# A change to a kernel

A Trainium2 kernel in Tile. Each change is traced through the code before it is run; then its result is given, and at the end why.

## The inputs

From the reference program:

~~~python
kernel_name = 'mk_cond_seq_d2_seqx_r4_11c476'
~~~

The reference program's inputs, by name, type and shape:

~~~text
x: float32 [64, 64, 256]
cond_1024: float32 [64, 256]
mask_BxSxSx11_ik0: int32 [64, 64, 64, 11]
L0_cond_W_self: float32 [256, 512]
L0_cond_b_self: float32 [256]
L0_cond_w_bias: float32 [11]
L0_cond_b_bias: float32 []
L0_cond_Wq: float32 [2, 256, 256]
L0_cond_bq: float32 [2, 256]
L0_cond_Wk: float32 [2, 256, 256]
L0_cond_bk: float32 [2, 256]
L0_cond_Wout: float32 [2, 16, 16, 256]
L0_cond_bout: float32 [2, 256]
L1_cond_Wqkv: float32 [256, 768]
L1_cond_bqkv: float32 [768]
L1_cond_Wproj: float32 [256, 256]
L1_cond_bproj: float32 [256]
L1_cond_W1: float32 [256, 1024]
L1_cond_b1: float32 [1024]
L1_cond_W2: float32 [1024, 256]
L1_cond_b2: float32 [256]
L1_cond_Wt: float32 [256, 1536]
L1_cond_bt: float32 [1536]
L1_cond_g1: float32 [256]
L1_cond_be1: float32 [256]
L1_cond_g2: float32 [256]
L1_cond_be2: float32 [256]
~~~

## The kernel

This version passes the check below.

~~~python
from contextlib import ExitStack
import concourse.bass as bass
import concourse.tile as tile
from concourse import mybir
from concourse.bass import ds, ts
from concourse.masks import make_identity
from concourse._compat import with_exitstack
F32 = mybir.dt.float32
I32 = mybir.dt.int32
AF = mybir.ActivationFunctionType
ALU = mybir.AluOpType
AX = mybir.AxisListType
PSUM = bass.MemoryType.PSUM
DRAM = bass.MemoryType.DRAM
P = 128
B, N, D = 64, 64, 256
H, HD = 16, 16
M = 20
L = 11
MLP = 1024
GB = 8
GT = GB * N
NG = B // GB
NT = GT // P
NEG = -9000000000000000.0
EPS = 1e-5
SCALE = 0.25
_COLS = [
    ("b_self", 2), ("bq0", 2), ("bq1", 2), ("bk0", 2), ("bk1", 2),
    ("bq", 2), ("bk", 2), ("bv", 2), ("bproj", 2), ("b1", 8), ("b2", 2), ("bt", 12),
    ("g1", 2), ("be1", 2), ("g2", 2), ("be2", 2),
]
COL = {}
NCOL = 0
for _n, _c in _COLS:
    COL[_n] = NCOL
    NCOL += _c
@with_exitstack
def graph_attention_then_dit_block(
    ctx: ExitStack,
    tc: tile.TileContext,
    x: bass.AP,
    x_t: bass.AP,
    cond: bass.AP,
    adj: bass.AP,
    adj_t: bass.AP,
    vecs: bass.AP,
    w_self: bass.AP,
    w_bias: bass.AP,
    b_bias: bass.AP,
    wq: bass.AP,
    wk: bass.AP,
    wout: bass.AP,
    bout: bass.AP,
    wqkv: bass.AP,
    wproj: bass.AP,
    w1: bass.AP,
    w2: bass.AP,
    wt: bass.AP,
    out: bass.AP,
):
    nc = tc.nc
    ctx.enter_context(tc.manual_schedule())
    const = ctx.enter_context(tc.tile_pool(name="const", bufs=1))
    wpool = ctx.enter_context(tc.tile_pool(name="weights", bufs=1))
    gp = ctx.enter_context(tc.tile_pool(name="group", bufs=1))
    two = ctx.enter_context(tc.tile_pool(name="two", bufs=2))
    small = ctx.enter_context(tc.tile_pool(name="small", bufs=2))
    dram = ctx.enter_context(tc.tile_pool(name="scratch", bufs=2, space=DRAM))
    ps = ctx.enter_context(tc.tile_pool(name="ps", bufs=1, space=PSUM))
    def unit(name):
        return gp.tile([P, 512], F32, tag="u", name=name, bufs=8)
    turn = [0]
    ring = [4]
    def bank(name):
        turn[0] = (turn[0] + 1) % ring[0]
        return ps.tile([P, 512], F32, tag=f"s{turn[0]}", name=name)
    def pair(which, name):
        return ps.tile([P, 2, 512], F32, tag=which, name=name)
    class Group:
        pass
    groups = [Group() for _ in range(NG)]
    def load_x(g):
        G = groups[g]
        G.x = two.tile([P, NT, D], F32, tag="x_g", name="x_g")
        nc.sync.dma_start(G.x, x[ts(g, GT), :].rearrange("(j p) f -> p j f", p=P))
    def load_xT(g):
        G = groups[g]
        G.xT = gp.tile([P, 2, GT], F32, tag="xT", name="xT")
        nc.sync.dma_start(G.xT, x_t[:, ts(g, GT)].rearrange("(c p) t -> p c t", p=P))
    def load_adj(g):
        G = groups[g]
        G.adj = []
        for src in (adj[ts(g, GT), 0 : M * L], adj_t[ts(g, GT), :]):
            a_d = two.tile([P, NT, M * L], I32, tag="a_d", name="a_d")
            nc.sync.dma_start(a_d, src.rearrange("(j p) c -> p j c", p=P))
            G.adj.append(a_d)
    def load_w(name, src, k, n, eng):
        t = wpool.tile([P, k, n], F32, tag=name, name=name)
        eng.dma_start(t, src.rearrange("(k p) n -> p k n", p=P))
        return t
    w_self_sb = load_w("w_self", w_self[0:D], 2, D, nc.scalar)
    load_xT(0)
    vec = const.tile([P, NCOL], F32, name="vec")
    nc.scalar.dma_start(vec, vecs)
    cond_sb = unit("cond_sb")
    nc.sync.dma_start(cond_sb[0:B, 0:D], cond)
    load_x(0)
    w_self_q = unit("w_self_q").rearrange("p (k n) -> p k n", k=2)
    nc.scalar.dma_start(w_self_q, w_self[D : 2 * D].rearrange("(k p) n -> p k n", p=P))
    load_adj(0)
    wb = const.tile([P, L], F32, name="wb")
    nc.gpsimd.dma_start(wb, w_bias.partition_broadcast(P))
    bb = const.tile([P, 1], F32, name="bb")
    nc.gpsimd.dma_start(bb, b_bias.partition_broadcast(P))
    bout_sb = const.tile([4 * M, 2 * D], F32, name="bout_sb")
    nc.gpsimd.dma_start(bout_sb, bout.partition_broadcast(4 * M))
    wk_sb = [load_w(f"wk{d}", wk[d], 2, D, nc.scalar) for d in range(2)]
    wout_sb = load_w("wout", wout, 2, 2 * D, nc.scalar)
    wq_sb = [load_w(f"wq{d}", wq[d], 2, D, nc.scalar) for d in range(2)]
    def col(name, c):
        return vec[:, COL[name] + c : COL[name] + c + 1]
    ident = const.tile([P, P], F32, name="ident")
    make_identity(nc, ident)
    hmask = const.tile([P, 8], F32, name="hmask")
    nc.gpsimd.memset(hmask, SCALE)
    nc.gpsimd.affine_select(
        out=hmask, in_=hmask, pattern=[[-HD, 8]], compare_op=ALU.is_ge, fill=0.0, base=0, channel_multiplier=1
    )
    nc.gpsimd.affine_select(
        out=hmask, in_=hmask, pattern=[[HD, 8]], compare_op=ALU.is_ge, fill=0.0, base=HD - 1, channel_multiplier=-1
    )
    hmask4 = const.tile([P, 4], F32, name="hmask4")
    nc.gpsimd.tensor_tensor(hmask4, hmask[:, 0:4], hmask[:, 4:8], ALU.add)
    mhalf = const.tile([P, 2], F32, name="mhalf")
    nc.gpsimd.memset(mhalf, -0.5)
    vblk = const.tile([6 * M, GB, 3, 6 * HD], F32, name="vblk")
    nc.gpsimd.memset(vblk, 0.0)
    v1 = [const.tile([P, 2, 2, 8, 2, HD], F32, name=f"v1_{i}") for i in range(2)]
    for t in v1:
        nc.gpsimd.memset(t, 0.0)
    siluT = const.tile([P, 2, B], F32, name="siluT")
    qwT = const.tile([P, 2, B], F32, name="qwT")
    gate = const.tile([P, 4, B], F32, name="gate")
    amp1 = const.tile([P, 2, B], F32, name="amp1")
    off1 = const.tile([P, 2, B], F32, name="off1")
    amp2 = const.tile([P, 2, B], F32, name="amp2")
    off2 = const.tile([P, 2, B], F32, name="off2")
    def conditioning_of_self():
        pc = bank("pc")
        for c in range(2):
            nc.tensor.transpose(pc[:, ts(c, B)], cond_sb[0:B, ts(c, P)], ident[0:B, 0:B])
        condT = unit("condT")[:, 0 : 2 * B].rearrange("p (c b) -> p c b", c=2)
        nc.vector.tensor_copy(condT, pc[:, 0 : 2 * B].rearrange("p (c b) -> p c b", c=2))
        nc.scalar.activation(siluT, condT, AF.Silu)
        pq = bank("pqw")
        for c in range(2):
            for k in range(2):
                nc.tensor.matmul(
                    pq[:, ts(c, B)], w_self_q[:, k, ts(c, P)], condT[:, k, :], start=(k == 0), stop=(k == 1)
                )
        nc.vector.tensor_copy(qwT, pq[:, 0 : 2 * B].rearrange("p (c b) -> p c b", c=2))
    tp_of = {}
    def time_projection(t):
        wt_sb = unit("wt_sb").rearrange("p (k n) -> p k n", k=2)
        nc.sync.dma_start(wt_sb, wt[:, ts(t, 2 * P)].rearrange("(k p) n -> p k n", p=P))
        pt = bank("pt")
        for c in range(2):
            for k in range(2):
                nc.tensor.matmul(pt[:, ts(c, B)], wt_sb[:, k, ts(c, P)], siluT[:, k, :], start=(k == 0), stop=(k == 1))
        if t % 3 == 2:
            dst = gate[:, ts(t // 3, 2), :]
        else:
            dst = unit("tp")[:, 0 : 2 * B].rearrange("p (c b) -> p c b", c=2)
        c0 = COL["bt"] + 2 * t
        nc.vector.tensor_tensor(
            dst, pt[:, 0 : 2 * B].rearrange("p (c b) -> p c b", c=2),
            vec[:, c0 : c0 + 2].unsqueeze(2).to_broadcast([P, 2, B]), ALU.add,
        )
        tp_of[t] = dst
        if t % 3 == 1:
            amp, off, g_, be_ = ((amp1, off1, "g1", "be1"), (amp2, off2, "g2", "be2"))[t // 3]
            shift, scale = tp_of[t - 1], tp_of[t]
            for c in range(2):
                nc.vector.tensor_scalar(amp[:, c, :], scale[:, c, :], 1.0, col(g_, c), ALU.add, ALU.mult)
                nc.vector.tensor_scalar(off[:, c, :], scale[:, c, :], 1.0, col(be_, c), ALU.add, ALU.mult)
                nc.vector.tensor_tensor(off[:, c, :], off[:, c, :], shift[:, c, :], ALU.add)
    def nonzero_rows(g):
        G = groups[g]
        rs = small.tile([P, NT], F32, tag="rs", name="rs", bufs=1)
        nc.vector.tensor_reduce(rs, G.x, AX.X, ALU.add)
        G.nzb = gp.tile([P, GT], F32, tag="nzb", name="nzb")
        if g == 0:
            nzw = unit("nzw").rearrange("p (j n) -> p j n", j=NT)
            nc.vector.tensor_scalar(nzw, rs.unsqueeze(2).to_broadcast([P, NT, P]), 0.0, None, ALU.not_equal)
            pz = bank("pz")
            for j in range(NT):
                nc.tensor.matmul(pz[:, ts(j, P)], nzw[:, j, :], ident, start=True, stop=True)
            nc.scalar.copy(G.nzb, pz)
            return
        nz = small.tile([P, NT], F32, tag="nz", name="nz", bufs=1)
        nc.vector.tensor_scalar(nz, rs, 0.0, None, ALU.not_equal)
        nzd = dram.tile([GT], F32, tag="nzd", name="nzd")
        nc.sync.dma_start(nzd.rearrange("(j p) -> p j", p=P), nz)
        nc.sync.dma_start(G.nzb, nzd.partition_broadcast(P))
    def self_features(g, c):
        G = groups[g]
        if c == 0:
            G.sfT = two.tile([P, 2, GT], F32, tag="sfT", name="sfT")
            G.kv = gp.tile([P, 2, GB * M], F32, tag="kv", name="kv")
        tq = gp.tile([P, GT], F32, tag="tq", name="tq")
        nc.gpsimd.tensor_tensor(
            tq.rearrange("p (b n) -> p b n", n=N), G.nzb.rearrange("p (b n) -> p b n", n=N),
            qwT[:, c, ts(g, GB)].unsqueeze(2).to_broadcast([P, GB, N]), ALU.mult,
        )
        pf = bank("pf")
        for k in range(2):
            nc.tensor.matmul(pf, w_self_sb[:, k, ts(c, P)], G.xT[:, k, :], start=(k == 0), stop=(k == 1))
        nc.vector.scalar_tensor_tensor(G.sfT[:, c, :], pf, col("b_self", c), tq, ALU.add, ALU.add)
        nc.gpsimd.tensor_copy(
            G.kv[:, c, :].rearrange("p (b m) -> p b m", m=M),
            G.sfT[:, c, :].rearrange("p (b n) -> p b n", n=N)[:, :, 0:M],
        )
    def mask_step(g, i):
        G = groups[g]
        rows = NT * M
        d, what = divmod(i, 3)
        if i == 0:
            G.cnt = small.tile([P, 2 * rows], F32, tag="cnt", name="cnt", bufs=1)
            G.vb = small.tile([P, 2 * rows], F32, tag="vb", name="vb", bufs=1)
        a3 = G.adj[d].rearrange("p j (m l) -> p (j m) l", l=L) if d < 2 else None
        if d < 2 and what == 0:
            nc.vector.tensor_reduce(G.cnt[:, ts(d, rows)], a3, AX.X, ALU.add)
        elif d < 2 and what == 1:
            nc.vector.tensor_tensor(a3.bitcast(F32), a3, wb.unsqueeze(1).to_broadcast([P, rows, L]), ALU.mult)
        elif d < 2:
            nc.vector.tensor_reduce(G.vb[:, ts(d, rows)], a3.bitcast(F32), AX.X, ALU.add)
        else:
            G.keep = small.tile([P, 2, NT, M], F32, tag="keep", name="keep")
            keep_f = G.keep.rearrange("p d j m -> p (d j m)")
            nc.vector.tensor_scalar(keep_f, G.cnt, 0.0, None, ALU.is_gt)
            G.term = small.tile([P, 2, NT, M], F32, tag="term", name="term")
            term_f = G.term.rearrange("p d j m -> p (d j m)")
            nc.vector.tensor_scalar(term_f, keep_f, -1.0, -NEG, ALU.add, ALU.mult)
            nc.vector.scalar_tensor_tensor(term_f, G.vb, bb, term_f, ALU.add, ALU.add)
    def graph_v(g, h2):
        G = groups[g]
        if h2 == 0:
            G.vd = dram.tile([GB * M, 2 * D], F32, tag="vd", name="vd")
        pv = bank("pv")
        for k in range(2):
            nc.tensor.matmul(
                pv[0 : 4 * M, :], G.kv[:, k, ts(h2, 4 * M)], wout_sb[:, k, :], start=(k == 0), stop=(k == 1)
            )
        v_sb = small.tile([4 * M, 2 * D], F32, tag="v_sb", name="v_sb")
        nc.vector.tensor_tensor(v_sb, pv[0 : 4 * M, :], bout_sb, ALU.add)
        nc.sync.dma_start(G.vd[ts(h2, 4 * M), :], v_sb)
    def graph_v_spread(g):
        src = groups[g].vd.rearrange("(b m) (d f) -> d m b f", m=M, d=2)
        for r in range(3):
            n = (6 if r == 0 else 5) * HD
            first = 0 if r == 0 else (6 + 5 * (r - 1)) * HD
            for d in range(2):
                nc.sync.dma_start(vblk[ds((2 * r + d) * M, M), :, r, 0:n], src[d][:, :, ds(first, n)])
    def graph_k(g, d):
        G = groups[g]
        if d == 0:
            G.kT = gp.tile([P, NT, 2, 2, 2 * M], F32, tag="kT", name="kT")
        pk = bank("pk")
        for c in range(2):
            for k in range(2):
                nc.tensor.matmul(
                    pk[:, ts(c, GB * M)], wk_sb[d][:, k, ts(c, P)], G.kv[:, k, :], start=(k == 0), stop=(k == 1)
                )
        for c in range(2):
            nc.scalar.activation(
                G.kT[:, :, d, c, :], pk[:, ts(c, GB * M)].rearrange("p (j r) -> p j r", j=NT), AF.Identity,
                bias=col(f"bk{d}", c),
            )
    def graph_q(g, d, c):
        G = groups[g]
        if d == 0 and c == 0:
            G.qT = gp.tile([P, 2, 2, GT], F32, tag="qT", name="qT")
        pq = bank("pqT")
        for k in range(2):
            nc.tensor.matmul(pq, wq_sb[d][:, k, ts(c, P)], G.sfT[:, k, :], start=(k == 0), stop=(k == 1))
        nc.scalar.activation(G.qT[:, d, c, :], pq, AF.Identity, bias=col(f"bq{d}", c))
    class Tile:
        pass
    def graph_keys(g, j):
        G = groups[g]
        G.kblk = getattr(G, "kblk", {})
        kblk = G.kblk[j] = two.tile([P, 2, 2, 2, 4 * M], F32, tag="kblk", name="kblk")
        nc.gpsimd.tensor_tensor(
            kblk.rearrange("p d c s (h m) -> p (d c s) h m", h=4),
            G.kT[:, j].rearrange("p d c (s m) -> p (d c s) m", s=2).unsqueeze(2).to_broadcast([P, 8, 4, M]),
            hmask4.unsqueeze(1).unsqueeze(3).to_broadcast([P, 8, 4, M]), ALU.mult,
        )
    def graph_scores(g, j, which):
        G = groups[g]
        t = Tile()
        t.g, t.j = g, j
        t.pa = pair(which, "pa")
        kblk = G.kblk[j]
        for d in range(2):
            for c in range(2):
                for r in range(2):
                    for s in range(2):
                        nc.tensor.matmul(
                            t.pa[ts(s, N), r, ds((2 * d + c) * 4 * M, 4 * M)],
                            G.qT[ts(r, 64), d, c, ds(j * P + s * N, N)],
                            kblk[ts(r, 64), d, c, s, :], start=True, stop=True,
                        )
        return t
    def graph_masked(t):
        G, j = groups[t.g], t.j
        t.w = two.tile([P, H, 2, M], F32, tag="w", name="w")
        for d in range(2):
            nc.vector.tensor_tensor(
                t.w[:, :, d, :].rearrange("p (r h) m -> p r h m", r=2),
                t.pa[:, :, ts(d, 8 * M)].rearrange("p r (h m) -> p r h m", h=8),
                G.keep[:, d, j, :].unsqueeze(1).unsqueeze(1).to_broadcast([P, 2, 8, M]), ALU.mult,
            )
        nc.gpsimd.tensor_tensor(t.w, t.w, G.term[:, :, j, :].unsqueeze(1).to_broadcast([P, H, 2, M]), ALU.add)
    def graph_exp(t):
        wf = t.w.rearrange("p h d m -> p (h d) m")
        mx = small.tile([P, 2 * H], F32, tag="mx", name="mx")
        nc.vector.tensor_reduce(mx, wf, AX.X, ALU.max)
        nc.vector.tensor_tensor(wf, wf, mx.unsqueeze(2).to_broadcast([P, 2 * H, M]), ALU.subtract)
        nc.scalar.activation(wf, wf, AF.Exp)
    def graph_normal(t):
        wf = t.w.rearrange("p h d m -> p (h d) m")
        sm = small.tile([P, 2 * H], F32, tag="sm", name="sm")
        nc.vector.tensor_reduce(sm, wf, AX.X, ALU.add)
        nc.vector.reciprocal(sm, sm)
        nc.gpsimd.tensor_tensor(wf, wf, sm.unsqueeze(2).to_broadcast([P, 2 * H, M]), ALU.mult)
    def graph_turned(t):
        wT = t.wT = gp.tile([6 * M, 6, P], F32, tag="wT", name="wT")
        pa, pb = bank("pwa"), bank("pwb")
        for i in range(6):
            nh = 3 if i < 5 else 1
            nc.tensor.transpose(
                (pa if i < 4 else pb)[0 : 2 * nh * M, ts(i % 4, P)],
                t.w[:, ds(3 * i, nh)].rearrange("p h d m -> p (h d m)"), ident,
            )
        nc.scalar.copy(wT[:, 0:4, :], pa[0 : 6 * M, :].rearrange("p (i t) -> p i t", i=4))
        nc.scalar.copy(wT[:, 4, :], pb[0 : 6 * M, 0:P])
        nc.scalar.copy(wT[0 : 2 * M, 5, :], pb[0 : 2 * M, ts(1, P)])
    def graph_output(t, po):
        G, j, wT = groups[t.g], t.j, t.wT
        for c in range(2):
            nc.tensor.matmul(
                po[:, ts(c, P)], G.sfT[:, c, ts(j, P)], ident, start=(c == 0), stop=False, skip_group_check=True
            )
        for i in range(6):
            nh = 3 if i < 5 else 1
            for s in range(2):
                nc.tensor.matmul(
                    po[ts(s, N), ds(i * 3 * HD, nh * HD)], wT[0 : 2 * nh * M, i, ts(s, N)],
                    vblk[0 : 2 * nh * M, 2 * j + s, 0:nh, ts(i, HD)],
                    start=False, stop=(i == 5), skip_group_check=True,
                )
        if j == 0:
            G.x1 = two.tile([P, NT, D], F32, tag="x1", name="x1")
        nc.vector.scalar_tensor_tensor(G.x1[:, j, :], po[:, 0:D], 0.0, G.x[:, j, :], ALU.max, ALU.add)
    def norm_stats(key, xs, j):
        if j % 2 == 0:
            key.mv = getattr(key, "mv", {})
            key.mv[j // 2] = small.tile([P, 2, 2], F32, tag="mv", name="mv", bufs=3)
        st = small.tile([P, 6], F32, tag="st", name="st")
        nc.vector.bn_stats(st, xs[:, j, :])
        nc.vector.bn_aggr(key.mv[j // 2][:, j % 2, :], st)
    def norm_rstd(key, j2):
        key.rstd = small.tile([P, 2], F32, tag="rstd", name="rstd")
        nc.vector.tensor_scalar(key.rstd, key.mv[j2][:, :, 1], EPS, None, ALU.add)
        nc.gpsimd.tensor_tensor(key.rstd, key.rstd, mhalf, ALU.pow)
    def normed(key, xs, j2):
        key.xn = two.tile([P, 2, D], F32, tag="xn", name="xn")
        for i in range(2):
            nc.vector.tensor_scalar(
                key.xn[:, i, :], xs[:, 2 * j2 + i, :], key.mv[j2][:, i, 0:1], key.rstd[:, i : i + 1],
                ALU.subtract, ALU.mult,
            )
    def modulated(key, hT, j2, amp, off, g):
        pt = bank("phT")
        for c in range(2):
            for i in range(2):
                nc.tensor.transpose(pt[:, ds((2 * c + i) * P, P)], key.xn[:, i, ts(c, P)], ident)
        h4 = hT[:, :, ts(j2, 2 * P)].rearrange("p c (b n) -> p c b n", n=N)
        b4 = ds(g * GB + 4 * j2, 4)
        nc.vector.tensor_tensor(
            h4, pt.rearrange("p (c b n) -> p c b n", c=2, n=N),
            amp[:, :, b4].unsqueeze(3).to_broadcast([P, 2, 4, N]), ALU.mult,
        )
        nc.gpsimd.tensor_tensor(h4, h4, off[:, :, b4].unsqueeze(3).to_broadcast([P, 2, 4, N]), ALU.add)
    def new_hT(name):
        return gp.tile([P, 2, GT], F32, tag=name, name=name)
    def block_qk(g, i, c):
        G = groups[g]
        if i == 1 and c == 0:
            G.qk = gp.tile([P, 2, 2, GT], F32, tag="qk", name="qk")
        pp = bank("pqk")
        for k in range(2):
            nc.tensor.matmul(pp, wqkv_sb[:, k, ds(i * D + c * P, P)], G.hT[:, k, :], start=(k == 0), stop=(k == 1))
        nc.scalar.activation(G.qk[:, i, c, :], pp, AF.Identity, bias=col("bk" if i else "bq", c))
    def block_v(g, j2):
        pv = bank("pv1")
        for t in range(2):
            for k in range(2):
                nc.tensor.matmul(
                    pv[:, ts(t, D)], groups[g].hT[:, k, ts(2 * j2 + t, P)], wqkv_sb[:, k, 2 * D : 3 * D],
                    start=(k == 0), stop=(k == 1),
                )
        pv5 = pv.rearrange("p (t i r e) -> p t i r e", t=2, i=8, r=2)
        for r in range(2):
            for s in range(2):
                nc.scalar.copy(v1[j2][ts(r, N), s, :, :, r, :], pv5[ts(s, N), :, :, r, :])
    def block_keys(g, j):
        G = groups[g]
        G.kb = getattr(G, "kb", {})
        kb = G.kb[j] = two.tile([P, 2, 2, 4 * N], F32, tag="kb", name="kb")
        for c in range(2):
            nc.gpsimd.tensor_tensor(
                kb[:, c].rearrange("p s (h m) -> p s h m", h=4),
                G.qk[:, 1, c, ts(j, P)].rearrange("p (s m) -> p s m", s=2).unsqueeze(2).to_broadcast([P, 2, 4, N]),
                hmask4.unsqueeze(1).unsqueeze(3).to_broadcast([P, 2, 4, N]), ALU.mult,
            )
    def block_scores(g, j):
        G = groups[g]
        t = Tile()
        t.g, t.j = g, j
        t.pa = pair("pe", "psc")
        for c in range(2):
            for r in range(2):
                for s in range(2):
                    nc.tensor.matmul(
                        t.pa[ts(s, N), r, ts(c, 4 * N)], G.qk[ts(r, 64), 0, c, ds(j * P + s * N, N)],
                        G.kb[j][ts(r, 64), c, s, :], start=True, stop=True,
                    )
        return t
    def block_exp(t):
        pa3 = t.pa.rearrange("p r (h m) -> p (r h) m", m=N)
        mx = small.tile([P, H], F32, tag="mx1", name="mx1")
        nc.vector.tensor_reduce(mx, pa3, AX.X, ALU.max)
        t.pr = two.tile([P, H, N], F32, tag="pr", name="pr")
        nc.vector.tensor_tensor(t.pr, pa3, mx.unsqueeze(2).to_broadcast([P, H, N]), ALU.subtract)
        nc.scalar.activation(t.pr, t.pr, AF.Exp)
    def block_normal(t):
        sm = small.tile([P, H], F32, tag="sm1", name="sm1")
        nc.vector.tensor_reduce(sm, t.pr, AX.X, ALU.add)
        nc.vector.reciprocal(sm, sm)
        nc.gpsimd.tensor_tensor(t.pr, t.pr, sm.unsqueeze(2).to_broadcast([P, H, N]), ALU.mult)
    def block_turned(t):
        t.pT = gp.tile([P, 8, P], F32, tag="pT", name="pT")
        for q4 in range(2):
            pt = bank("ppT")
            for i in range(4):
                nc.tensor.transpose(
                    pt[:, ts(i, P)], t.pr[:, ts(q4 * 4 + i, 2), :].rearrange("p h m -> p (h m)"), ident
                )
            nc.scalar.copy(t.pT[:, ts(q4, 4), :], pt.rearrange("p (i t) -> p i t", i=4))
    def block_attended(t, pa):
        G, j = groups[t.g], t.j
        for c in range(2):
            for s in range(2):
                for i in range(4):
                    nc.tensor.matmul(
                        pa[ts(i, 32), ds(c * P + s * N, N)],
                        v1[j // 2][:, s, j % 2, 4 * c + i].rearrange("p r e -> p (r e)"),
                        t.pT[:, 4 * c + i, ts(s, N)], start=True, stop=True,
                        tile_position=(0, 32 * i),
                    )
        if j == 0:
            G.aoT = gp.tile([P, 2, GT], F32, tag="aoT", name="aoT")
        nc.vector.tensor_tensor(
            G.aoT[:, :, ts(j, P)], pa[:, 0 : 2 * P].rearrange("p (c t) -> p c t", c=2),
            vec[:, COL["bv"] : COL["bv"] + 2].unsqueeze(2).to_broadcast([P, 2, P]), ALU.add,
        )
    def gated(dst, py, bname, which, g, c):
        nc.vector.scalar_tensor_tensor(
            dst.rearrange("p (b n) -> p b n", n=N), py.rearrange("p (b n) -> p b n", n=N),
            col(bname, c), gate[:, 2 * which + c, ts(g, GB)].unsqueeze(2).to_broadcast([P, GB, N]),
            ALU.add, ALU.mult,
        )
    def block_proj(g, c):
        G = groups[g]
        py = bank("pproj")
        for k in range(2):
            nc.tensor.matmul(py, wproj_sb[:, k, ts(c, P)], G.aoT[:, k, :], start=(k == 0), stop=(k == 1))
        if c == 0:
            G.yT = []
        G.yT.append(unit("yT"))
        gated(G.yT[c], py, "bproj", 0, g, c)
    def residual(yT, dst, res, j2):
        pt = bank("pyT")
        for jj in range(2):
            for c in range(2):
                nc.tensor.transpose(pt[:, ds(jj * D + c * P, P)], yT[c][:, ts(2 * j2 + jj, P)], ident)
        nc.vector.tensor_tensor(
            dst[:, ts(j2, 2), :], pt.rearrange("p (j f) -> p j f", j=2), res[:, ts(j2, 2), :], ALU.add
        )
    def mlp_up(g, m):
        G = groups[g]
        if m == 0:
            G.u = []
        pu = bank("pu")
        for k in range(2):
            nc.tensor.matmul(pu, w1_sb[:, k, ts(m, P)], G.h2T[:, k, :], start=(k == 0), stop=(k == 1))
        G.u.append(unit("u"))
        nc.scalar.activation(G.u[m], pu, AF.Gelu, bias=col("b1", m))
    def mlp_down(g, c, *ms):
        G = groups[g]
        for m in ms:
            if m == 0:
                G.py = ps.tile([P, 512], F32, tag="s3", name="py")
            nc.tensor.matmul(G.py, w2_sb[:, m, ts(c, P)], G.u[m], start=(m == 0), stop=(m == 7))
    def mlp_gated(g, c):
        G = groups[g]
        if c == 0:
            y = gp.tile([P, 2, GT], F32, tag="h2T", name="y2T")
            G.y2T = [y[:, i, :] for i in range(2)]
        gated(G.y2T[c], G.py, "b2", 1, g, c)
    def mlp_out(g, j2):
        G = groups[g]
        residual(G.y2T, G.x2, G.x2, j2)
        if j2 == 1:
            nc.sync.dma_start(out[ts(g, GT), :].rearrange("(j p) f -> p j f", p=P), G.x2)
    def slot(g, j, before, fill):
        ring[0] = 3
        turn[0] %= 3
        e_on, c_on = 0 <= g < NG, g + 1 < NG
        Eb, Cb = before
        E = block_scores(g, j) if e_on else None
        C = graph_scores(g + 1, j, "pc") if c_on else None
        fill("f0")
        if j + 1 < NT:
            if e_on:
                block_keys(g, j + 1)
            if c_on:
                graph_keys(g + 1, j + 1)
        if E:
            block_exp(E)
        if C:
            graph_masked(C)
        if Eb:
            block_turned(Eb)
        if Cb:
            graph_turned(Cb)
        fill("d0")
        if E:
            block_normal(E)
        fill("f1")
        if C:
            graph_exp(C)
        if Eb:
            block_attended(Eb, pair("pe", "pao")[:, 0])
        if Cb:
            graph_output(Cb, pair("pc", "po")[:, 0])
            norm_stats(groups[g + 1], groups[g + 1].x1, j - 1)
        fill("f2")
        if C:
            graph_normal(C)
        fill("d1")
        fill("f3")
        return E, C
    def boundary(g, before):
        Eb, Cb = before
        ring[0] = 4 if g < NG else 3
        turn[0] %= 3
        e_on, c_on, a_on, m_on = 0 <= g < NG, g + 1 < NG, g + 2 < NG, g - 2 >= 0
        G = groups[g] if e_on else None
        if c_on:
            graph_k(g + 1, 0)
            graph_k(g + 1, 1)
        if m_on and g < NG:
            mlp_gated(g - 2, 1)
        if c_on:
            graph_v(g + 1, 1)
            graph_keys(g + 1, 0)
        if m_on and g < NG:
            mlp_out(g - 2, 0)
            mlp_out(g - 2, 1)
        if Eb:
            block_turned(Eb)
        if Cb:
            graph_turned(Cb)
        if g == NG:
            mlp_down(g - 2, 1, *range(4))
        if c_on:
            graph_q(g + 1, 0, 0)
        if Eb:
            block_attended(Eb, pair("pe", "pao")[:, 0])
        if Cb:
            graph_output(Cb, pair("pc", "po")[:, 0])
            norm_stats(G, G.x1, 3)
            norm_rstd(G, 1)
        if c_on:
            graph_v_spread(g + 1)
            graph_q(g + 1, 0, 1)
        if a_on:
            load_x(g + 2)
            load_xT(g + 2)
            load_adj(g + 2)
        if Eb:
            block_proj(g - 1, 0)
        if Cb:
            normed(G, G.x1, 1)
        if Eb:
            block_proj(g - 1, 1)
        if Cb:
            modulated(G, G.hT, 1, amp1, off1, g)
        if c_on:
            graph_q(g + 1, 1, 0)
        K = [Tile(), Tile()]
        if Eb:
            A = groups[g - 1]
            A.x2 = two.tile([P, NT, D], F32, tag="x2", name="x2")
            for j2 in range(2):
                residual(A.yT, A.x2, A.x1, j2)
                for i in range(2):
                    norm_stats(K[j2], A.x2, 2 * j2 + i)
                norm_rstd(K[j2], j2)
        if g == NG:
            mlp_down(g - 2, 1, 4, 5)
        if e_on:
            block_qk(g, 1, 0)
            block_qk(g, 1, 1)
            block_keys(g, 0)
        if Eb:
            for j2 in range(2):
                normed(K[j2], A.x2, j2)
        if e_on:
            block_qk(g, 0, 0)
        if Eb:
            A.h2T = new_hT("h2T") if g < NG else gp.tile([P, 2, GT], F32, tag="hT", name="h2T")
            modulated(K[0], A.h2T, 0, amp2, off2, g - 1)
        if g == NG:
            mlp_down(g - 2, 1, 6, 7)
        if e_on:
            block_qk(g, 0, 1)
        if Eb:
            modulated(K[1], A.h2T, 1, amp2, off2, g - 1)
        if c_on:
            graph_q(g + 1, 1, 1)
        if a_on and g >= 0:
            nonzero_rows(g + 2)
    def half_normed(g, step):
        G = groups[g]
        if step == 0:
            norm_rstd(G, 0)
        elif step == 1:
            normed(G, G.x1, 0)
        else:
            G.hT = new_hT("hT")
            modulated(G, G.hT, 0, amp1, off1, g)
    def period(g):
        m, n, a = g - 1, g + 1, g + 2
        def up(*ms):
            return [(mlp_up, m, i) for i in ms] if m >= 0 else []
        def down(c, *ms):
            return [(mlp_down, m, c) + ms] if m >= 0 and (g < NG - 1 or c == 0) else []
        def masks(*steps):
            return [(mask_step, a, i) for i in steps] if a < NG else []
        def ahead(f, *args):
            return [(f, a) + args] if a < NG else []
        def next_(f, *args):
            return [(f, n) + args] if n < NG else []
        fills = [
            {
                "d0": masks(0),
                "f1": [(block_v, g, 0)],
                "f2": [(block_v, g, 1)],
                "d1": masks(1),
                "f3": up(0, 1, 2, 3),
            },
            {
                "f0": down(0, 0, 1),
                "d0": masks(2),
                "f1": ahead(self_features, 0),
                "f2": ahead(self_features, 1),
                "d1": masks(3),
                "f3": up(4, 5),
            },
            {
                "f0": down(0, 2, 3),
                "d0": masks(4),
                "f1": down(0, 4, 5),
                "f2": ahead(graph_v, 0),
                "d1": masks(5) + next_(half_normed, 0),
                "f3": up(6, 7),
            },
            {
                "f0": down(0, 6, 7),
                "d0": masks(6) + next_(half_normed, 1) + ([(mlp_gated, m, 0)] if m >= 0 else []),
                "f1": down(1, 0, 1, 2),
                "f2": next_(half_normed, 2),
                "f3": down(1, 3, 4, 5, 6, 7),
            },
        ]
        before = None, None
        for j in range(NT):
            def fill(where):
                for f, *args in fills[j].get(where, []):
                    f(*args)
            before = slot(g, j, before, fill)
        return before
    def first_period():
        graph_keys(0, 1)
        c = [graph_scores(0, 0, "pc"), graph_scores(0, 1, "pe")]
        for i in range(2):
            graph_masked(c[i])
        time_projection(0)
        time_projection(1)
        graph_keys(0, 2)
        for i in range(2):
            graph_exp(c[i])
        nonzero_rows(1)
        for i in range(2):
            graph_normal(c[i])
        graph_keys(0, 3)
        time_projection(2)
        c += [graph_scores(0, 2, "pc"), graph_scores(0, 3, "pe")]
        for i in range(2):
            graph_turned(c[i])
            graph_masked(c[2 + i])
            if i == 0:
                self_features(1, 0)
            graph_output(c[i], bank("po"))
            norm_stats(groups[0], groups[0].x1, i)
            graph_exp(c[2 + i])
            mask_step(1, i)
        half_normed(0, 0)
        self_features(1, 1)
        for i in range(2):
            graph_normal(c[2 + i])
            mask_step(1, 2 + i)
        half_normed(0, 1)
        graph_v(1, 0)
        half_normed(0, 2)
        graph_turned(c[2])
        time_projection(3)
        graph_output(c[2], bank("po"))
        norm_stats(groups[0], groups[0].x1, 2)
        time_projection(4)
        time_projection(5)
        for i in range(4, 7):
            mask_step(1, i)
        return None, c[3]
    conditioning_of_self()
    nonzero_rows(0)
    self_features(0, 0)
    self_features(0, 1)
    for i in range(7):
        mask_step(0, i)
    graph_v(0, 0)
    boundary(-1, (None, None))
    wqkv_sb = load_w("wqkv", wqkv, 2, 3 * D, nc.scalar)
    wproj_sb = load_w("wproj", wproj, 2, D, nc.scalar)
    w1_sb = load_w("w1", w1, 2, MLP, nc.scalar)
    w2_sb = load_w("w2", w2, 8, D, nc.scalar)
    before = first_period()
    for g in range(NG):
        boundary(g, before)
        before = period(g)
    boundary(NG, before)
    last = NG - 1
    mlp_gated(last - 1, 1)
    ring[0] = 3
    turn[0] = 0
    for i in range(9):
        if i < 8:
            mlp_up(last, i)
        if i == 1:
            mlp_out(last - 1, 0)
            mlp_out(last - 1, 1)
        if i > 0:
            mlp_down(last, 0, i - 1)
    mlp_gated(last, 0)
    mlp_down(last, 1, *range(8))
    mlp_gated(last, 1)
    ring[0] = 4
    mlp_out(last, 0)
    mlp_out(last, 1)
def kernel(**inputs):
    import numpy as np
    import concourse.bacc as bacc
    from concourse.bass_utils import run_bass_kernel_spmd
    a = {k: np.asarray(v) for k, v in inputs.items()}
    l0 = {k[len("L0_cond_"):]: v for k, v in a.items() if k.startswith("L0_cond_")}
    l1 = {k[len("L1_cond_"):]: v for k, v in a.items() if k.startswith("L1_cond_")}
    adj = a["mask_BxSxSx11_ik0"]
    order = np.arange(D).reshape(2, 2, 4, HD).transpose(1, 0, 2, 3).reshape(-1)
    in_order = np.concatenate([order, D + order, 2 * D + np.arange(D)])
    l1["bqkv"], l1["Wqkv"] = l1["bqkv"][in_order], l1["Wqkv"][:, in_order]
    for name in ("Wq", "bq", "Wk", "bk"):
        l0[name] = l0[name][:, order]
    v_order = np.concatenate([np.arange(r, H, 3) for r in range(3)])
    for name in ("Wout", "bout"):
        v = l0[name]
        l0[name] = v.reshape((2, H, HD) + v.shape[3 if name == "Wout" else 2 :])[:, v_order]
    vectors = [
        l0["b_self"], l0["bq"][0], l0["bq"][1], l0["bk"][0], l0["bk"][1],
        l1["bqkv"], l1["bproj"], l1["b1"], l1["b2"], l1["bt"],
        l1["g1"], l1["be1"], l1["g2"], l1["be2"],
    ]
    arrays = {
        "x": a["x"].reshape(B * N, D),
        "x_t": a["x"].reshape(B * N, D).T,
        "cond": a["cond_1024"],
        "adj": adj.reshape(B * N, N * L),
        "adj_t": adj[:, :M].transpose(0, 2, 1, 3).reshape(B * N, M * L),
        "vecs": np.concatenate([v.reshape(-1, P) for v in vectors]).T,
        "w_self": l0["W_self"].T,
        "w_bias": l0["w_bias"],
        "b_bias": l0["b_bias"].reshape(1),
        "wq": l0["Wq"].transpose(0, 2, 1),
        "wk": l0["Wk"].transpose(0, 2, 1),
        "wout": l0["Wout"].transpose(3, 0, 1, 2).reshape(D, 2 * D),
        "bout": l0["bout"].reshape(2 * D),
        "wqkv": l1["Wqkv"],
        "wproj": l1["Wproj"],
        "w1": l1["W1"],
        "w2": l1["W2"],
        "wt": l1["Wt"],
    }
    nc = bacc.Bacc("TRN2", target_bir_lowering=False, num_devices=1)
    sent, args = {}, []
    for name, v in arrays.items():
        v = np.ascontiguousarray(v)
        sent[f"in_{name}"] = v
        args.append(nc.dram_tensor(f"in_{name}", v.shape, mybir.dt.from_np(v.dtype), kind="ExternalInput").ap())
    args.append(nc.dram_tensor("out_0", (B * N, D), F32, kind="ExternalOutput").ap())
    with tile.TileContext(nc) as tc:
        graph_attention_then_dit_block(tc, *args)
    r = run_bass_kernel_spmd(nc, [sent], core_ids=[0])
    return r.results[0]["out_0"].reshape(B, N, D)
~~~

## The check

Each version is built for the chip and then run in the instruction-level simulator with its race detector on. The run must end, and the outputs must be finite and agree with the reference within bounds. A version can fail by a data race, a semaphore race, a deadlock, NaN or inf, wrong values, a read of memory that it has not written, or a refusal by the build. The simulator fills memory that was never written with NaN and refuses most reads of bytes that still belong to an earlier tile. Tile gives a tile its slot at its first write; tiles of one tag take their slots in the order in which the code first writes them, while other ready work may be reordered; a deadlock over slots is found when the kernel is built. The race detector takes semaphore waits and drains, with what follows from them, as order. Queue order serves between TensorE's matmuls and transposes, except in the row-tile case below; on another engine it does not order a compute instruction's write after an earlier compute instruction's read, whatever the distance. It also counts as data races, when nothing orders them, two engines on one PSUM bank and 32-partition quadrant, reads included; two matmuls from different row tiles of one tiling mode into one bank and quadrant; and two Pool instructions in which different Q7 cores both read or both write the same 16 partitions, the cores being counted from each operand's start partition. A wait on an engine's compute instruction covers its earlier compute instructions. Most reads of SBUF or PSUM bytes last written under another tensor's name are refused, padding included.

## Change 1, to the kernel above

~~~diff
--- before.py
+++ after.py
@@ -109,6 +109,7 @@
     w_self_q = unit("w_self_q").rearrange("p (k n) -> p k n", k=2)
     nc.scalar.dma_start(w_self_q, w_self[D : 2 * D].rearrange("(k p) n -> p k n", p=P))
     load_adj(0)
+    load_x(1)
     wb = const.tile([P, L], F32, name="wb")
     nc.gpsimd.dma_start(wb, w_bias.partition_broadcast(P))
     bb = const.tile([P, 1], F32, name="bb")
@@ -118,6 +119,12 @@
     wk_sb = [load_w(f"wk{d}", wk[d], 2, D, nc.scalar) for d in range(2)]
     wout_sb = load_w("wout", wout, 2, 2 * D, nc.scalar)
     wq_sb = [load_w(f"wq{d}", wq[d], 2, D, nc.scalar) for d in range(2)]
+    wt_sb = []
+    def load_wt(t):
+        wt_sb.append(unit("wt_sb").rearrange("p (k n) -> p k n", k=2))
+        nc.scalar.dma_start(wt_sb[t], wt[:, ts(t, 2 * P)].rearrange("(k p) n -> p k n", p=P))
+    for t in range(4):
+        load_wt(t)
     def col(name, c):
         return vec[:, COL[name] + c : COL[name] + c + 1]
     ident = const.tile([P, P], F32, name="ident")
@@ -162,16 +169,14 @@
         nc.vector.tensor_copy(qwT, pq[:, 0 : 2 * B].rearrange("p (c b) -> p c b", c=2))
     tp_of = {}
     def time_projection(t):
-        wt_sb = unit("wt_sb").rearrange("p (k n) -> p k n", k=2)
-        nc.sync.dma_start(wt_sb, wt[:, ts(t, 2 * P)].rearrange("(k p) n -> p k n", p=P))
         pt = bank("pt")
         for c in range(2):
             for k in range(2):
-                nc.tensor.matmul(pt[:, ts(c, B)], wt_sb[:, k, ts(c, P)], siluT[:, k, :], start=(k == 0), stop=(k == 1))
+                nc.tensor.matmul(pt[:, ts(c, B)], wt_sb[t][:, k, ts(c, P)], siluT[:, k, :], start=(k == 0), stop=(k == 1))
         if t % 3 == 2:
             dst = gate[:, ts(t // 3, 2), :]
         else:
-            dst = unit("tp")[:, 0 : 2 * B].rearrange("p (c b) -> p c b", c=2)
+            dst = small.tile([P, 2, B], F32, tag="tp", name="tp")
         c0 = COL["bt"] + 2 * t
         nc.vector.tensor_tensor(
             dst, pt[:, 0 : 2 * B].rearrange("p (c b) -> p c b", c=2),
@@ -181,16 +186,18 @@
         if t % 3 == 1:
             amp, off, g_, be_ = ((amp1, off1, "g1", "be1"), (amp2, off2, "g2", "be2"))[t // 3]
             shift, scale = tp_of[t - 1], tp_of[t]
-            for c in range(2):
-                nc.vector.tensor_scalar(amp[:, c, :], scale[:, c, :], 1.0, col(g_, c), ALU.add, ALU.mult)
-                nc.vector.tensor_scalar(off[:, c, :], scale[:, c, :], 1.0, col(be_, c), ALU.add, ALU.mult)
-                nc.vector.tensor_tensor(off[:, c, :], off[:, c, :], shift[:, c, :], ALU.add)
+            g2, be2 = (
+                vec[:, COL[n_] : COL[n_] + 2].unsqueeze(2).to_broadcast([P, 2, B]) for n_ in (g_, be_)
+            )
+            nc.vector.scalar_tensor_tensor(amp, scale, 1.0, g2, ALU.add, ALU.mult)
+            nc.vector.scalar_tensor_tensor(off, scale, 1.0, be2, ALU.add, ALU.mult)
+            nc.vector.tensor_tensor(off, off, shift, ALU.add)
     def nonzero_rows(g):
         G = groups[g]
         rs = small.tile([P, NT], F32, tag="rs", name="rs", bufs=1)
         nc.vector.tensor_reduce(rs, G.x, AX.X, ALU.add)
         G.nzb = gp.tile([P, GT], F32, tag="nzb", name="nzb")
-        if g == 0:
+        if g < 2:
             nzw = unit("nzw").rearrange("p (j n) -> p j n", j=NT)
             nc.vector.tensor_scalar(nzw, rs.unsqueeze(2).to_broadcast([P, NT, P]), 0.0, None, ALU.not_equal)
             pz = bank("pz")
@@ -203,20 +210,27 @@
         nzd = dram.tile([GT], F32, tag="nzd", name="nzd")
         nc.sync.dma_start(nzd.rearrange("(j p) -> p j", p=P), nz)
         nc.sync.dma_start(G.nzb, nzd.partition_broadcast(P))
+    def self_cond(g, c):
+        G = groups[g]
+        G.tq = getattr(G, "tq", {})
+        G.tq[c] = two.tile([P, GT], F32, tag="tq", name="tq")
+        nc.gpsimd.tensor_tensor(
+            G.tq[c].rearrange("p (b n) -> p b n", n=N), G.nzb.rearrange("p (b n) -> p b n", n=N),
+            qwT[:, c, ts(g, GB)].unsqueeze(2).to_broadcast([P, GB, N]), ALU.mult,
+        )
+    def self_product(g, c):
+        G = groups[g]
+        if c == 0:
+            G.pf = {}
+        pf = G.pf[c] = bank("pf")
+        for k in range(2):
+            nc.tensor.matmul(pf, w_self_sb[:, k, ts(c, P)], G.xT[:, k, :], start=(k == 0), stop=(k == 1))
     def self_features(g, c):
         G = groups[g]
         if c == 0:
             G.sfT = two.tile([P, 2, GT], F32, tag="sfT", name="sfT")
             G.kv = gp.tile([P, 2, GB * M], F32, tag="kv", name="kv")
-        tq = gp.tile([P, GT], F32, tag="tq", name="tq")
-        nc.gpsimd.tensor_tensor(
-            tq.rearrange("p (b n) -> p b n", n=N), G.nzb.rearrange("p (b n) -> p b n", n=N),
-            qwT[:, c, ts(g, GB)].unsqueeze(2).to_broadcast([P, GB, N]), ALU.mult,
-        )
-        pf = bank("pf")
-        for k in range(2):
-            nc.tensor.matmul(pf, w_self_sb[:, k, ts(c, P)], G.xT[:, k, :], start=(k == 0), stop=(k == 1))
-        nc.vector.scalar_tensor_tensor(G.sfT[:, c, :], pf, col("b_self", c), tq, ALU.add, ALU.add)
+        nc.vector.scalar_tensor_tensor(G.sfT[:, c, :], G.pf[c], col("b_self", c), G.tq[c], ALU.add, ALU.add)
         nc.gpsimd.tensor_copy(
             G.kv[:, c, :].rearrange("p (b m) -> p b m", m=M),
             G.sfT[:, c, :].rearrange("p (b n) -> p b n", n=N)[:, :, 0:M],
@@ -472,10 +486,8 @@
                     )
         if j == 0:
             G.aoT = gp.tile([P, 2, GT], F32, tag="aoT", name="aoT")
-        nc.vector.tensor_tensor(
-            G.aoT[:, :, ts(j, P)], pa[:, 0 : 2 * P].rearrange("p (c t) -> p c t", c=2),
-            vec[:, COL["bv"] : COL["bv"] + 2].unsqueeze(2).to_broadcast([P, 2, P]), ALU.add,
-        )
+        for c in range(2):
+            nc.scalar.activation(G.aoT[:, c, ts(j, P)], pa[:, ts(c, P)], AF.Identity, bias=col("bv", c))
     def gated(dst, py, bname, which, g, c):
         nc.vector.scalar_tensor_tensor(
             dst.rearrange("p (b n) -> p b n", n=N), py.rearrange("p (b n) -> p b n", n=N),
@@ -530,6 +542,7 @@
         turn[0] %= 3
         e_on, c_on = 0 <= g < NG, g + 1 < NG
         Eb, Cb = before
+        fill("p")
         E = block_scores(g, j) if e_on else None
         C = graph_scores(g + 1, j, "pc") if c_on else None
         fill("f0")
@@ -544,23 +557,24 @@
             graph_masked(C)
         if Eb:
             block_turned(Eb)
+        fill("f1")
         if Cb:
             graph_turned(Cb)
-        fill("d0")
         if E:
             block_normal(E)
-        fill("f1")
+        fill("d0")
         if C:
             graph_exp(C)
         if Eb:
             block_attended(Eb, pair("pe", "pao")[:, 0])
+        fill("f2")
         if Cb:
             graph_output(Cb, pair("pc", "po")[:, 0])
             norm_stats(groups[g + 1], groups[g + 1].x1, j - 1)
-        fill("f2")
+        fill("d1")
         if C:
             graph_normal(C)
-        fill("d1")
+        fill("d2")
         fill("f3")
         return E, C
     def boundary(g, before):
@@ -569,13 +583,14 @@
         turn[0] %= 3
         e_on, c_on, a_on, m_on = 0 <= g < NG, g + 1 < NG, g + 2 < NG, g - 2 >= 0
         G = groups[g] if e_on else None
-        if c_on:
+        if c_on and g > 0:
             graph_k(g + 1, 0)
             graph_k(g + 1, 1)
         if m_on and g < NG:
             mlp_gated(g - 2, 1)
+        if c_on and g > 0:
+            graph_v(g + 1, 1)
         if c_on:
-            graph_v(g + 1, 1)
             graph_keys(g + 1, 0)
         if m_on and g < NG:
             mlp_out(g - 2, 0)
@@ -586,7 +601,7 @@
             graph_turned(Cb)
         if g == NG:
             mlp_down(g - 2, 1, *range(4))
-        if c_on:
+        if c_on and g > 0:
             graph_q(g + 1, 0, 0)
         if Eb:
             block_attended(Eb, pair("pe", "pao")[:, 0])
@@ -596,7 +611,8 @@
             norm_rstd(G, 1)
         if c_on:
             graph_v_spread(g + 1)
-            graph_q(g + 1, 0, 1)
+            if g > 0:
+                graph_q(g + 1, 0, 1)
         if a_on:
             load_x(g + 2)
             load_xT(g + 2)
@@ -609,8 +625,11 @@
             block_proj(g - 1, 1)
         if Cb:
             modulated(G, G.hT, 1, amp1, off1, g)
-        if c_on:
+        if c_on and g > 0:
             graph_q(g + 1, 1, 0)
+        if g == 0:
+            mask_step(1, 3)
+            mask_step(1, 4)
         K = [Tile(), Tile()]
         if Eb:
             A = groups[g - 1]
@@ -642,8 +661,11 @@
             modulated(K[1], A.h2T, 1, amp2, off2, g - 1)
         if c_on:
             graph_q(g + 1, 1, 1)
-        if a_on and g >= 0:
+        if a_on:
             nonzero_rows(g + 2)
+        if g == 0:
+            mask_step(1, 5)
+            mask_step(1, 6)
     def half_normed(g, step):
         G = groups[g]
         if step == 0:
@@ -667,33 +689,34 @@
             return [(f, n) + args] if n < NG else []
         fills = [
             {
+                "f1": [(block_v, g, 0), (block_v, g, 1)],
                 "d0": masks(0),
-                "f1": [(block_v, g, 0)],
-                "f2": [(block_v, g, 1)],
-                "d1": masks(1),
-                "f3": up(0, 1, 2, 3),
+                "d2": masks(1) + ahead(self_cond, 0) + ahead(self_cond, 1),
+                "f3": up(0, 1, 2, 3) if g > 0 else [(time_projection, t) for t in (3, 4, 5)],
             },
             {
                 "f0": down(0, 0, 1),
-                "d0": masks(2),
-                "f1": ahead(self_features, 0),
-                "f2": ahead(self_features, 1),
-                "d1": masks(3),
+                "f1": ahead(self_product, 0),
+                "d0": ahead(self_features, 0),
+                "f2": ahead(self_product, 1),
+                "d1": ahead(self_features, 1),
+                "d2": masks(2, 3),
                 "f3": up(4, 5),
             },
             {
                 "f0": down(0, 2, 3),
+                "f1": down(0, 4, 5),
                 "d0": masks(4),
-                "f1": down(0, 4, 5),
                 "f2": ahead(graph_v, 0),
-                "d1": masks(5) + next_(half_normed, 0),
+                "d2": masks(5) + next_(half_normed, 0),
                 "f3": up(6, 7),
             },
             {
+                "p": next_(half_normed, 1),
                 "f0": down(0, 6, 7),
-                "d0": masks(6) + next_(half_normed, 1) + ([(mlp_gated, m, 0)] if m >= 0 else []),
-                "f1": down(1, 0, 1, 2),
-                "f2": next_(half_normed, 2),
+                "f1": next_(half_normed, 2) + ([(mlp_gated, m, 0)] if m >= 0 else []),
+                "f2": down(1, 0, 1, 2),
+                "d2": masks(6),
                 "f3": down(1, 3, 4, 5, 6, 7),
             },
         ]
@@ -705,55 +728,78 @@
             before = slot(g, j, before, fill)
         return before
     def first_period():
-        graph_keys(0, 1)
         c = [graph_scores(0, 0, "pc"), graph_scores(0, 1, "pe")]
         for i in range(2):
             graph_masked(c[i])
+        self_product(1, 0)
+        self_product(1, 1)
+        graph_keys(0, 2)
+        nonzero_rows(1)
+        for i in range(2):
+            graph_exp(c[i])
+            self_cond(1, i)
+        for i in range(2):
+            self_features(1, i)
         time_projection(0)
         time_projection(1)
-        graph_keys(0, 2)
-        for i in range(2):
-            graph_exp(c[i])
-        nonzero_rows(1)
         for i in range(2):
             graph_normal(c[i])
+        c.append(graph_scores(0, 2, "pc"))
         graph_keys(0, 3)
+        c.append(graph_scores(0, 3, "pe"))
+        mask_step(1, 0)
+        graph_turned(c[0])
+        graph_masked(c[2])
+        graph_k(1, 0)
+        graph_output(c[0], bank("po"))
+        norm_stats(groups[0], groups[0].x1, 0)
+        graph_turned(c[1])
+        graph_masked(c[3])
+        graph_k(1, 1)
+        graph_exp(c[2])
+        graph_output(c[1], bank("po"))
+        norm_stats(groups[0], groups[0].x1, 1)
+        half_normed(0, 0)
+        graph_q(1, 0, 0)
+        graph_exp(c[3])
+        graph_v(1, 0)
+        graph_normal(c[2])
+        graph_v(1, 1)
+        graph_normal(c[3])
+        half_normed(0, 1)
+        graph_q(1, 0, 1)
+        half_normed(0, 2)
         time_projection(2)
-        c += [graph_scores(0, 2, "pc"), graph_scores(0, 3, "pe")]
-        for i in range(2):
-            graph_turned(c[i])
-            graph_masked(c[2 + i])
-            if i == 0:
-                self_features(1, 0)
-            graph_output(c[i], bank("po"))
-            norm_stats(groups[0], groups[0].x1, i)
-            graph_exp(c[2 + i])
-            mask_step(1, i)
-        half_normed(0, 0)
-        self_features(1, 1)
-        for i in range(2):
-            graph_normal(c[2 + i])
-            mask_step(1, 2 + i)
-        half_normed(0, 1)
-        graph_v(1, 0)
-        half_normed(0, 2)
+        mask_step(1, 1)
         graph_turned(c[2])
-        time_projection(3)
+        graph_q(1, 1, 0)
         graph_output(c[2], bank("po"))
         norm_stats(groups[0], groups[0].x1, 2)
-        time_projection(4)
-        time_projection(5)
-        for i in range(4, 7):
-            mask_step(1, i)
+        mask_step(1, 2)
         return None, c[3]
     conditioning_of_self()
+    for t in (4, 5):
+        load_wt(t)
+    self_product(0, 0)
+    self_product(0, 1)
+    load_xT(1)
     nonzero_rows(0)
-    self_features(0, 0)
-    self_features(0, 1)
+    for c in range(2):
+        self_cond(0, c)
+        self_features(0, c)
+    for d in range(2):
+        graph_k(0, d)
+    for h2 in range(2):
+        graph_v(0, h2)
+    graph_v_spread(0)
+    graph_keys(0, 0)
+    graph_keys(0, 1)
     for i in range(7):
         mask_step(0, i)
-    graph_v(0, 0)
-    boundary(-1, (None, None))
+    load_adj(1)
+    for d in range(2):
+        for c in range(2):
+            graph_q(0, d, c)
     wqkv_sb = load_w("wqkv", wqkv, 2, 3 * D, nc.scalar)
     wproj_sb = load_w("wproj", wproj, 2, D, nc.scalar)
     w1_sb = load_w("w1", w1, 2, MLP, nc.scalar)
~~~

### Trace

1. Hunks, in order.
- `load_x(1)` moves up front: tag `x_g`, 2 slots.
- `load_wt` preloads `wt` into `unit` tiles (tag `u`, 8 slots) on the scalar queue.
- `time_projection` reads `wt_sb[t]`; `tp` moves to `small`, 2 slots; amp/off become wide `scalar_tensor_tensor`.
- `nonzero_rows` uses the PE path for g < 2.
- `self_features` splits into `self_cond` (tag `tq`, now `two`), `self_product` (banks `s*`) and `self_features`.
- `aoT` is written by ScalarE.
- `slot` gets fills `p` and `d2`, and others move.
- `boundary` skips k, v and three q calls at g = 0, adds `mask_step(1, 3..6)`, and drops the `g >= 0` guard.
- `fills`, `first_period` and the prologue are rewritten; `boundary(-1)` is gone.

2. Is everything from `boundary(-1)` still done? It gave group 0 its keys, second V half, keys 0, four q products and the spread, and loaded x, xT and adj of group 1. The prologue has `graph_k(0, d)`, `graph_v(0, h2)`, `graph_v_spread(0)`, `graph_keys(0, 0)`, all `graph_q(0, d, c)`, `load_xT(1)` and `load_adj(1)`; `load_x(1)` is at the top. For group 1, `first_period` has both k, both v and q (0,0), (0,1), (1,0); the fourth, `graph_q(g + 1, 1, 1)`, stays under plain `if c_on`. `graph_keys(0, 1)` moved to the prologue. Nothing is missing.

3. Tag `u`, 8 slots. First writes: cond_sb, w_self_q, wt0..wt3, condT, wt4, wt5, nzw(0), nzw(1). wt5 is ninth and needs cond_sb or w_self_q back; both are last read inside `conditioning_of_self()`, ahead of it. nzw(0) takes another of the freed slots. Does nzw(1) stall? wt0..wt5 hold six of eight, with condT and nzw(0) finished, so two slots are free. Only strict rotation would send it to wt0's slot, whose reader `time_projection(0)` comes later; Tile allocates from a free pool, so it need not wait for wt0. wt3..wt5 end in period 0, and the first `u` of the MLP comes in period 1.

4. Banks. From turn 0 with ring 4: pc s1, pqw s2, pf s3 and s0, pz s1. Both pf tiles are held across pz, which takes another bank. `self_features` frees them; k take s2, s3, v s0, s1, q s2, s3, s0, s1. In `first_period`: pf s2, s3, pz s0, features, tp s1, s2. Each later bank has its consumer beside its producer. The turn ends at 0.

5. Ring 3 in a period: `self_product(a, 0)` takes bank X, `graph_turned` takes X+1 and X+2, `self_features(a, 0)` frees X, and `self_product(a, 1)` takes X again. No cycle. The count is 21 in period 0, 22 in boundary 1 (turn 2), 26 in period 1 (turn 1). Boundary 2 then puts `graph_k(3, 1)` on s3 while `G.py` waits for `mlp_gated(0, 1)`, written after it. The matmul waits for a VectorE instruction that needs only earlier py matmuls, so the wait ends. The printed code before the change counts to turn 2 there, making `graph_k(3, 0)` wait in the same way: here a first write placed in code before its predecessor's release does build.

6. Tag `a_d`, 2 slots. In `boundary(0)`, `load_adj(2)` precedes `mask_step(1, 3)`, (1, 4) and (1, 5), which still read group 1's second tile. Does its second DMA deadlock? It waits for VectorE's `mask_step(1, 5)`. Behind it on the sync queue are only the nzd and nzb transfers of `nonzero_rows(2)`. VectorE before step 5 needs `load_x(2)`, queued ahead of the adjacency, and nothing from those later transfers. The spread is ahead too. So the wait is met; the tile object read by step 3 is `groups[1].adj[1]`, whose slot is kept until step 5. A delay, not a cycle.

7. Other single-slot tags. xT(1) is loaded after `self_product(0, 1)`; xT(2) after group 1's products. kT(1) first appears after `graph_keys(0, 3)`; qT(1) after `graph_scores(0, 3)`. kv(1) comes after `graph_v(0, 1)`, kv(2) in period 0 after `graph_v(1, 1)`. nzb(1) follows `self_cond(0, 1)`. cnt and vb of group 1 follow `mask_step(0, 6)`. wT goes turned, output, turned. `w` has two slots: `graph_masked(c[2])` follows `graph_turned(c[0])`, and c[3] follows c[1]'s.

8. `x_g`: groups 0 and 1 fill two slots; `load_x(2)` sits after the last `graph_output` of group 0. vd(2) appears in period 0 after spread(0). vblk is rewritten by spread(1) after group 0's last output.

9. Values. `half_normed(0, 2)` reads amp1 and off1, written in `time_projection(1)`, earlier. gate 0..1 comes from t = 2 in `first_period`; gate 2..3, amp2, off2 from t = 3, 4, 5 in period 0; first uses are in boundary 1 or later. `(scale + 1) * g2` matches the removed per-c form, with broadcast over B. tp has two slots: tp0 and tp1, then tp3 and tp4. Softmax keep(1) is made by `mask_step(1, 6)` at the end of boundary 0, before period 0 reads it. In fills, masks still run 0 to 6 in order; `half_normed` step 0 at j = 2 `d2` follows stats 0 and 1.

10. At j = 3, `mlp_gated(m, 0)` in f1 follows `down(0, 6, 7)` in f0 and precedes `down(1, 0, 1, 2)` in f2, which replaces `G.py`. y2T reuses the `h2T` slot after `mlp_up` 7 at j = 2. Good.

11. ScalarE reads `pa[:, ts(c, P)]` in PSUM and writes SBUF fp32, legal by the Trainium skill's PSUM page. That page makes any two engines on one bank and quadrant an error, but TensorE's writes feed these reads, and the next `pe` tile waits for release, so the accesses are ordered. Bias `col("bv", c)` matches the old broadcast.

12. Space, per partition with 32-byte padding: const 24448, weights 38912, group 62208, two 74624, small 10016; total 210208. The Trainium skill's SBUF page gives about 208 KiB usable after the scratch. It fits with about 2,600 bytes left.

13. Weighing: no missing producer, no cycle and no new unordered pair was found. The riskiest access is the second DMA of `load_adj(2)` over a tile still awaiting `mask_step(1, 5)`; the order on sync and VectorE closes it, since nothing before step 5 needs a later sync transfer. A residual doubt is the slot policy for nzw(1), a deadlock if rotated. The forecast is a pass.

Verdict before the run: it passes the check (chance of passing: 83 in 100).

### Result

The version passed the check. It also gave the right result on a Trainium2 chip.

## Why change 1 passed

A near version deadlocked:

~~~text
DeadlockException: Deadlock detected!
Tile pt_350 (needed by I-351, InstMatmult from kernel.py::175) is waiting for a slot of tag 's2' of pool 'ps' (bufs=1); all of that tag's slots are held by pf_312.
If the tiles on a line above must be live at the same time, raise bufs= for their tag or give some of them another tag.
  line 879, in kernel: with tile.TileContext(nc) as tc:
~~~

From that version to this one:

~~~diff
--- before.py
+++ after.py
@@ -739,10 +739,10 @@
             graph_exp(c[i])
             self_cond(1, i)
+        for i in range(2):
+            self_features(1, i)
         time_projection(0)
         time_projection(1)
         for i in range(2):
             graph_normal(c[i])
-        for i in range(2):
-            self_features(1, i)
         c.append(graph_scores(0, 2, "pc"))
         graph_keys(0, 3)
~~~

The easiest break is in `first_period`. Both `self_product(1, i)` results stay in PSUM until `self_features(1, i)` reads them. The turn stands at 1 there, so the two `pf` tiles take s2 and s3, `pz` takes s0, and the two time projections take s1 and s2. The second `pt` therefore needs the slot of the first `pf`.

This version writes `self_features(1, i)` ahead of `time_projection(0)`. The VectorE read `G.pf[c]` comes earlier, and s2 is free in time.

The near version put that loop after `graph_normal`. Its message shows the result: `pt_350` waits for 's2', held by `pf_312`. The likely cycle is this: the matmul waits for VectorE's `self_features`. On VectorE, under `manual_schedule()`, the `tensor_tensor` of `time_projection(1)` stands before it and needs that same matmul. That the engine keeps the written order is inferred.

A later release alone is no cycle. `graph_k` on s3 also waits for a later `mlp_gated`, but ScalarE empties `graph_k`'s bank, so VectorE is not held.

The rule, one slot per tag and reuse after release, comes from the message and the code's `bufs=1`.

The trace in hindsight. The forecast was right. Step 4 decided it: "pf s2, s3, pz s0, features, tp s1, s2" recounts correctly and matches the tag and holder in the near version's message. It did not spell out that the second projection needs the first `pf` back, and the last step ranked the `load_adj(2)` wait as riskier. The counts 21, 22 and 26, the turns 0, 2 and 1, and the total 210208 all recount. Step 3 rested on a free pool of slots for `nzw(1)`, and the last step kept rotation as a doubt; the pass settles that it does not block this build. It also settles that the step 5 wait on s3 and the step 6 wait for `mask_step(1, 5)` are not cycles.

To carry over. When a change splits a PSUM product from its reader and lets a rotating bank tag advance in between, count the tags up to the reader. If one comes round again, check whether the new tile's own consumer stands before that reader on the same engine.
